# A change to a kernel

A Trainium2 kernel in Tile. Each change is traced through the code before it is run; then its result is given, and at the end why.

## The inputs

From the reference program:

~~~python
kernel_name = 'mk_decoder_preln_d2_seqx_r8_7d9336'
~~~

The reference program's inputs, by name, type and shape:

~~~text
x: float32 [4, 256, 256]
itok_BxS_13_99985: int32 [4, 256]
ctx_2048: float32 [4, 256, 256]
L0_attn_w_qkv: float32 [256, 768]
L0_attn_w_out: float32 [256, 256]
L0_attn_decay_param: float32 [16]
L0_ffn_W_up: float32 [1024, 256]
L0_ffn_b_up: float32 [1024]
L0_ffn_W_down: float32 [128, 1024]
L0_ffn_b_down: float32 [128]
L0_ffn_W_q: float32 [1024, 128]
L0_ffn_keys: float32 [8, 45, 2, 64]
L0_ffn_down_embed: float32 [2048, 128]
L0_ffn_up_embed: float32 [2048, 256]
L1_attn_conv_w: float32 [3, 256, 192]
L1_attn_conv_b: float32 [192]
L1_attn_wq: float32 [64, 8, 64]
L1_attn_bq: float32 [8, 64]
L1_attn_wk: float32 [64, 8, 64]
L1_attn_bk: float32 [8, 64]
L1_attn_wv: float32 [64, 8, 64]
L1_attn_bv: float32 [8, 64]
L1_attn_wo: float32 [8, 64, 64]
L1_attn_bo: float32 [64]
L1_attn_proj_w: float32 [64, 256]
L1_attn_proj_b: float32 [256]
L1_xattn_Wq: float32 [256, 256]
L1_xattn_bq: float32 [256]
L1_xattn_Wkv: float32 [256, 512]
L1_xattn_bkv: float32 [512]
L1_xattn_Wp: float32 [256, 256]
L1_xattn_bp: float32 [256]
L1_ffn_gate_w: float32 [16, 256]
L1_ffn_bias: float32 [16]
L1_ffn_shared_w1: float32 [176, 256]
L1_ffn_shared_w3: float32 [176, 256]
L1_ffn_shared_w2: float32 [256, 176]
L1_ffn_w1: float32 [16, 176, 256]
L1_ffn_w3: float32 [16, 176, 256]
L1_ffn_w2: float32 [16, 256, 176]
~~~

## The kernel

This version passes the check below. Parts that the changes do not touch are left out, as marked.

~~~python
import math
from contextlib import ExitStack
from types import SimpleNamespace
import numpy as np
import concourse.bass as bass
import concourse.tile as tile
from concourse import mybir
from concourse.masks import make_identity
F32 = mybir.dt.float32
BF16 = mybir.dt.bfloat16
I32 = mybir.dt.int32
U32 = mybir.dt.uint32
U8 = mybir.dt.uint8
AF = mybir.ActivationFunctionType
ALU = mybir.AluOpType
AX = mybir.AxisListType
PSUM = bass.MemoryType.PSUM
P = 128
D = 256
NT = 8
T = NT * P
NB = 4
EPS = 1e-5
ROUND = 12582912.0
VOCAB, NTE = 12500, 4
PH, PK, NKEY, PD = 8, 8, 45, 128
PM, PN = 64, 32
PQ = 16
AH, AW, ABLK = 8, 64, 16
XH, XD, UN = 16, 16, 6
NE, EI = 16, 176
GROUPS = ((0, 1, 2, 3, 4, 5), (6, 7))
NG, GMAX = len(GROUPS), 6
NSL = [2 * len(g) + NE - 1 for g in GROUPS]
MOST = (16, 11)
NQ = 8
EH = EI - P
N = T // NB
def bc(ap, axis, n):
    shape = list(ap.shape)
    shape.insert(axis, n)
    return ap.unsqueeze(axis).to_broadcast(shape)
class Clock:
    HOP = 0.15
    def __init__(self, nc):
        self.free = dict.fromkeys(("tensor", "scalar", "vector", "gpsimd", "sync"), 0.0)
        self.t = self.end = 0.0
        self.last = None
        for name in self.free:
            setattr(self, name, self._Engine(self, name, getattr(nc, name)))
    class _Engine:
        def __init__(self, clock, name, engine):
            self.clock, self.name, self.engine = clock, name, engine
        def __getattr__(self, op):
            emit = getattr(self.engine, op)
            def timed(*args, **kw):
                out = args[0] if args else kw["out"]
                self.clock.note(self.name, op, out, args, kw)
                return emit(*args, **kw)
            return timed
    def note(self, engine, op, out, args, kw):
        if engine == "sync":
            return
        n = math.prod(out.shape[1:])
        src = args[1] if len(args) > 1 and hasattr(args[1], "shape") else kw.get("in_", out)
        late = 0.0
        if engine == "tensor":
            held, moved = (args[1], args[2]) if op == "matmul" else (args[1], args[1])
            turns = 1 if moved.dtype != F32 else 4 if op == "matmul" else 2
            m = math.prod(held.shape[1:])
            cost = max(turns * n, turns * m if turns > 1 else 60) / 2100.0
            if m <= 64:
                cost *= 0.5
            late = 0.2
        elif engine == "scalar":
            cost = 0.2 + n * 0.00083 + (0.2 if "accum_out" in kw else 0)
        elif op == "indirect_dma_start":
            cost = 1.25
        elif engine == "gpsimd":
            cost = 0.3 + n * (0.0022 if op == "tensor_tensor" else 0.0008 if op == "memset" else 0.0012)
        elif op in ("max", "max_index", "tensor_reduce"):
            src = args[1] if op != "max_index" else args[2]
            cost = 0.15 + 0.00104 * math.prod(src.shape[1:]) + (0.09 if op == "max_index" else 0)
        elif op == "reciprocal":
            cost = 0.1 + 0.0064 * n
        elif op == "tensor_tensor_scan":
            cost = 0.16 + 0.0022 * n
        else:
            quick = op in ("tensor_scalar", "tensor_copy") and src.space != PSUM
            cost = 0.15 + (0.00054 if quick else 0.00104) * n
        self.cost = cost
        if self.last not in (None, engine):
            self.t = self.end + self.HOP
        start = max(self.free[engine], self.t)
        self.free[engine] = start + cost
        self.end = max(self.end, start + cost + late)
        self.last = engine
    def when(self, engine):
        return min(self.free["scalar"], self.free["vector"]) if engine == "either" else self.free[engine]
    def leave(self, out, src, scale=None, bias=None):
        n = math.prod(out.shape[1:])
        now = max(self.t, self.end)
        if max(now, self.free["scalar"]) + 0.2 + n * 0.00083 <= max(now, self.free["vector"]) + 0.15 + n * 0.00104:
            if scale is None and bias is None:
                self.scalar.copy(out, src)
            else:
                func = AF.Copy if bias is None else AF.Identity
                self.scalar.activation(out, src, func, **{k: v for k, v in (("scale", scale), ("bias", bias)) if v is not None})
        elif scale is None and bias is None:
            self.vector.tensor_copy(out, src)
        else:
            v, op = (scale, ALU.mult) if bias is None else (bias, ALU.add)
            self.vector.tensor_scalar(out, src, v, None, op)
    def weave(self, streams):
        live = self.live = list(streams)
        while live:
            able = []
            for s in live:
                t = s.t
                engine, wait = s.wait
                if wait is not None:
                    at = wait()
                    if at is None:
                        continue
                    t = max(t, at)
                able.append((max(t, self.when(engine)), t, s))
            _, t, s = min(able, key=lambda x: (x[0] - x[2].lead, x[2].rank, x[1]))
            self.now = s
            self.t = self.end = t
            self.last = None
            try:
                s.wait = next(s.gen)
            except StopIteration:
                live.remove(s)
                s.done = self.end
            s.t = self.end + self.HOP
    def fork(self, *gens):
        made = [Stream(g, (self.now.lead, self.now.rank), self.end + self.HOP) for g in gens]
        self.live.extend(made)
        yield "vector", lambda: max(s.done for s in made) if all(s.done is not None for s in made) else None
    def begin(self, gen):
        self.live.append(Stream(gen, (self.now.lead, self.now.rank), self.end + self.HOP))
        yield "gpsimd", None
class Stream:
    def __init__(self, gen, order=(0.0, 5), start=0.0):
        (self.lead, self.rank), self.gen, self.t, self.done = order, gen, start, None
        self.wait = "vector", None
class Banks:
    def __init__(self, clock, items):
        self.clock, self.free, self.held, self.leaving = clock, {i: 0.0 for i in items}, {}, set()
    def ready(self, n=1):
        return lambda: None if len(self.free) < n else sorted(self.free.values())[n - 1]
    def take(self, shape, dtype=F32):
        while not self.free:
            yield "tensor", self.ready()
        item = min(self.free, key=self.free.get)
        self.clock.t = max(self.clock.t, self.free.pop(item))
        pool, tag = item
        t = pool.tile(shape, dtype, name=tag.rstrip("0123456789"), tag=tag)
        self.held[id(t)] = item, t
        return t
    def several(self, n, shape, dtype=F32):
        while len(self.free) < n:
            yield "tensor", self.ready(n)
        made = []
        for _ in range(n):
            made.append((yield from self.take(shape, dtype)))
        return made
    def give(self, t):
        item, _ = self.held.pop(id(t))
        if item in self.leaving:
            self.leaving.remove(item)
        else:
            self.free[item] = self.clock.end
    def leave(self, items):
        self.leaving = {i for i in items if i not in self.free}
        for i in items:
            self.free.pop(i, None)
class Sets:
    def __init__(self, clock, n):
        self.clock, self.free = clock, dict.fromkeys(range(n), 0.0)
    def take(self):
        while not self.free:
            yield "tensor", lambda: min(self.free.values()) if self.free else None
        k = min(self.free, key=self.free.get)
        self.clock.t = max(self.clock.t, self.free.pop(k))
        return k
    def give(self, k):
        self.free[k] = self.clock.end
def decoder(ctx, tc, a, out):
    nc = tc.nc
    ck = Clock(nc)
    te_, ve_, se_, ge_ = ck.tensor, ck.vector, ck.scalar, ck.gpsimd
    base = ctx.enter_context(tc.tile_pool(name="base", bufs=1))
    dram = ctx.enter_context(tc.tile_pool(name="dram", bufs=1, space=bass.MemoryType.DRAM))
    front_ctx = ctx.enter_context(ExitStack())
    keep_ctx = ctx.enter_context(ExitStack())
    attend_ctx = ctx.enter_context(ExitStack())
    work_ctx = ctx.enter_context(ExitStack())
    late_ctx = ctx.enter_context(ExitStack())
    unit_ctx = ctx.enter_context(ExitStack())
    fin_ctx = ctx.enter_context(ExitStack())
    held_ctx = ctx.enter_context(ExitStack())
    A = SimpleNamespace(turned=None, scored=None, folded=None, cleared=[], spare=[], planned={}, mapped={}, loaded=None)
    wa = front_ctx.enter_context(tc.tile_pool(name="wa", bufs=1, side="right"))
    def load(pool, name, shape, view=None, dtype=F32):
        s = pool.tile(shape, dtype, name="w_" + name, tag="w_" + name)
        nc.sync.dma_start(s, a[name] if view is None else view)
        return s
    def rows(name):
        return a[name].rearrange("(k p) n -> p k n", p=P)
    xt = [base.tile([P, D], F32, name=f"x{t}", tag=f"x{t}") for t in range(NT)]
    def load_x(b):
        for t in (2 * b, 2 * b + 1):
            nc.sync.dma_start(xt[t], a["x"][t * P:(t + 1) * P, :])
    load_x(0)
    w_qkv = load(wa, "w_qkv", [P, 2, 3 * D], rows("w_qkv"))
    decay_in = load(wa, "decay", [P, 2])
    load_x(1)
    w_out = load(wa, "w_out", [P, 2, D], rows("w_out"))
    tok = load(wa, "tok", [P, NT], dtype=I32)
# ... lines 222 to 224 left out
    kvw = kv_ctx.enter_context(tc.tile_pool(name="kvw", bufs=1))
# ... lines 226 to 236 left out
    ident = base.tile([P, P], F32, name="ident", tag="ident")
    make_identity(nc, ident)
    identb = base.tile([P, P], BF16, name="identb", tag="identb")
    make_identity(nc, identb)
    iota16 = base.tile([P, NE], F32, name="iota16", tag="iota16")
    nc.gpsimd.iota(iota16, pattern=[[1, NE]], base=0, channel_multiplier=0,
                   allow_small_or_imprecise_dtypes=True)
    headones = wa.tile([P, P // XD, XD], F32, name="headones", tag="headones")
# ... lines 245 to 249 left out
    lower = base.tile([P, P], BF16, name="lower", tag="lower")
# ... lines 251 to 253 left out
    ones = base.tile([P, P], BF16, name="ones", tag="ones")
    nc.gpsimd.memset(ones, 1.0)
    iotat = base.tile([P, max(NSL)], F32, name="iotat", tag="iotat")
    nc.gpsimd.iota(iotat, pattern=[[1, max(NSL)]], base=0, channel_multiplier=0,
                   allow_small_or_imprecise_dtypes=True)
    iotar = base.tile([P, P], BF16, name="iotar", tag="iotar")
    nc.gpsimd.iota(iotar, pattern=[[1, P]], base=0, channel_multiplier=0, allow_small_or_imprecise_dtypes=True)
    rown = base.tile([P, 1], F32, name="rown", tag="rown")
    nc.gpsimd.iota(rown, pattern=[[0, 1]], base=0, channel_multiplier=1, allow_small_or_imprecise_dtypes=True)
    tilen = base.tile([P, GMAX * 2], F32, name="tilen", tag="tilen")
    nc.gpsimd.iota(tilen, pattern=[[1, GMAX], [0, 2]], base=0, channel_multiplier=0,
                   allow_small_or_imprecise_dtypes=True)
    sv = base.tile([P, 2], F32, name="sv", tag="sv")
    mhalf = base.tile([P, 2], F32, name="mhalf", tag="mhalf")
    nc.vector.memset(mhalf, -0.5)
    row64 = base.tile([P, 1], F32, name="row64", tag="row64")
    nc.vector.tensor_copy(row64, rown)
    nc.vector.tensor_scalar(row64[PM:P], row64[PM:P], float(PM), None, ALU.subtract)
    iotam = base.tile([P, PM], F32, name="iotam", tag="iotam")
    nc.gpsimd.iota(iotam, pattern=[[1, PM]], base=0, channel_multiplier=0, allow_small_or_imprecise_dtypes=True)
    fr = front_ctx.enter_context(tc.tile_pool(name="fr", bufs=1, side="right"))
    psum_ctx = ctx.enter_context(ExitStack())
    score_ctx = ctx.enter_context(ExitStack())
    psp = psum_ctx.enter_context(tc.tile_pool(name="psp", bufs=1, space=PSUM))
    bank_ctx = ctx.enter_context(ExitStack())
    psf = bank_ctx.enter_context(tc.tile_pool(name="psf", bufs=1, space=PSUM))
    kept, passed = [(psp, f"f{i}") for i in range(3)], [(psf, f"f{i}") for i in range(3, 7)]
    bank = Banks(ck, kept + passed)
    both = psp.tile([P, 2, D], F32, name="accs", tag="accs")
    accs = [both[:, i] for i in range(2)]
    nc.vector.memset(both, 0.0)
    def layernorm_T(pool, sfx, bank, tiles, dst, col0=0, store=None):
        fine = sfx[0] in "lr"
        n = len(tiles)
        mv = pool.tile([P, n, 2], F32, name="ln_mv", tag="ln_mv" + sfx)
        for i, t in enumerate(tiles):
            st = pool.tile([P, 6], F32, name="ln_st", tag="ln_st" + sfx, bufs=2)
# ... lines 291 to 294 left out
        ve = pool.tile([P, n], F32, name="ln_ve", tag="ln_ve" + sfx)
        ve_.tensor_scalar(ve, mv[:, :, 1], EPS, None, ALU.add)
        rstd = pool.tile([P, n], F32, name="ln_rstd", tag="ln_rstd" + sfx)
        ge_.tensor_tensor(rstd, ve, mhalf[:, 0:n], ALU.pow)
        yield "vector", None
        nmr = pool.tile([P, n], F32, name="ln_nmr", tag="ln_nmr" + sfx)
# ... lines 301 to 303 left out
        for i, t in enumerate(tiles):
            xn = pool.tile([P, D], F32, name="ln_xn", tag="ln_xn" + sfx, bufs=2)
# ... lines 306 to 320 left out
    dec = wa.tile([P, 2], F32, name="dec", tag="dec")
# ... lines 322 to 324 left out
    tokf = wa.tile([P, NT], F32, name="tokf", tag="tokf")
    nc.vector.tensor_copy(tokf, tok)
    ge = wa.tile([P, NTE + 1, NT], F32, name="ge", tag="ge")
# ... lines 328 to 331 left out
    emask = wa.tile([P, NTE, NT], F32, name="emask", tag="emask")
    nc.vector.tensor_tensor(emask, ge[:, 0:NTE, :], ge[:, 1:NTE + 1, :], ALU.subtract)
    nc.vector.tensor_scalar(emask, emask, 0.5, None, ALU.mult)
    M = SimpleNamespace(at=None)
    rowsT, mdram, picked, known, hTs_, hready, dense_, added = {}, {}, {}, {}, {}, {}, {}, {}
    fronts_left = [NB]
    def front(b):
        tiles = (2 * b, 2 * b + 1)
        o_ = str(b % 2)
        def t2(shape, name):
            return fr.tile(shape, F32, name=name, tag="f2" + o_, bufs=6)
        def own(shape, dtype, name, bufs=1):
            return fr.tile(shape, dtype, name=name, tag=name + o_, bufs=bufs)
        def brief(shape, dtype, name):
            return fr.tile(shape, dtype, name=name, tag=name)
# ... lines 347 to 455 left out
        hT = hTs_[b] = M.pool.tile([P, N], F32, name="hT", tag="hT", bufs=2)
# ... lines 457 to 485 left out
        def choose(i, t):
# ... lines 487 to 527 left out
            mdram[t] = dram.tile([P, PH * PK], U8, name=f"mdram{t}", tag=f"mdram{t}")
# ... lines 529 to 548 left out
        rowsT[b] = M.pool.tile([P, 3, 2, 64], F32, name="rowsT", tag="rowsT", bufs=2)
        se_.copy(rowsT[b], tq)
        bank.give(tq)
        known[b] = ck.end
        fronts_left[0] -= 1
        yield "vector", None
    summed, wide, chosen, drawn = {}, {}, {}, set()
    halves = (slice(0, 64), slice(64, 128))
    def tables():
        yield "vector", lambda: kv_done[0] if kv_done else None
        kv_ctx.close()
        M.pool = mix_ctx.enter_context(tc.tile_pool(name="mix", bufs=1))
        M.dt = load(M.pool, "dt", [P, PN, PM])
        M.ut = M.pool.tile([P, PN // 2, D], F32, name="w_ut", tag="w_ut")
# ... lines 563 to 565 left out
        M.zt = M.pool.tile([P, 64, 2, PN], F32, name="zt", tag="zt")
        M.parts = M.pool.tile([P, PQ, 2, 2, PN], F32, name="parts", tag="parts")
# ... lines 568 to 571 left out
        M.at = ck.end
# ... lines 573 to 592 left out
    def mixing(k, step):
        def fetch(j):
            b, c = j // 4, j % 4
            idx = M.pool.tile([P, 2 * PQ, PH * PK], U8, name="idx", tag=f"idx{k}")
            for i in range(2):
                src = mdram[2 * b + i][c * 32:(c + 1) * 32, :].rearrange("(o t) k -> o (t k)", o=1)
                nc.sync.dma_start(idx[halves[i]].rearrange("p t k -> p (t k)"), src.to_broadcast([64, 32 * PH * PK]))
            return idx, ck.end + 3.0
        held = None
        for j in range(k, NB * 4, step):
            b, c = j // 4, j % 4
            yield "vector", lambda: known.get(b)
            idx, landed = held or fetch(j)
            rT = rowsT[b][:, :, :, c * PQ:(c + 1) * PQ]
            turned = rT.rearrange("p j i q -> p j q i")
            jj = M.pool.tile([P, PQ, 2, PN], F32, name="jj", tag=f"jj{k}")
            ve_.tensor_tensor(jj, bc(bc(iotam[:, :PN], 1, 2), 1, PQ), bc(turned[:, 1], 3, PN), ALU.is_equal)
            yield "vector", None
            ways = []
            for i in range(2):
                aa = M.pool.tile([P, PQ, PM], F32, name="aa", tag=f"aa{k}{i}")
# ... lines 614 to 619 left out
            for h in range(2):
                for u in range(2):
                    (ge_ if h else ve_).tensor_scalar(ats[h][:, u], ix[:, h, u], row64, None, ALU.is_equal)
                yield "tensor", None
            held = fetch(j + step) if (j + step) // 4 in known else None
            sp = yield from bank.several(2, [P, PQ // 2, 2, PN])
            w = M.pool.tile([P, PQ, 2], F32, name="wq", tag=f"wq{k}")
# ... lines 627 to 636 left out
            for h in range(2):
# ... lines 638 to 640 left out
                bank.give(sp[h])
            ve_.tensor_tensor(w, w, turned[:, 2], ALU.mult)
            yield "scalar", None
            th = M.pool.tile([P, PQ, 2], F32, name="tq", tag=f"tq{k}")
# ... lines 645 to 653 left out
            if ("w", b) not in wide:
                wide["w", b] = M.pool.tile([P, 2, PN // 2, P], F32, name="ww", tag="ww")
# ... lines 656 to 675 left out
    def blend():
        for b in range(NB):
# ... lines 678 to 685 left out
            for i in range(2):
                t = 2 * b + i
                ve_.tensor_tensor(xt[t], acc[i], xt[t], ALU.add)
                bank.give(acc[i])
                added[t] = ck.end
            yield "vector", None
    def quantise(pool, src, scale, tag, k=0):
        v = src.rearrange("p i (h d) -> p (i h) d", d=XD)
        s = (pool if tag == "k" else A.keep).tile([P, 2 * XH], F32, name="qs_" + tag, tag=f"qs_{tag}{k}", bufs=2)
# ... lines 695 to 698 left out
        r = pool.tile([P, 2 * XH], F32, name="qr", tag=f"qr{k}")
# ... lines 700 to 711 left out
    KV = SimpleNamespace()
    kv_done = []
    def keys_values():
        fr = kvw
        vi = kvw.tile([P, NT, D], BF16, name="vi", tag="vi")
        KV.kdram = dram.tile([P, 8, T], BF16, name="kdram", tag="kdram")
        KV.vdram = dram.tile([P, NT, D], BF16, name="vdram", tag="vdram")
        k3 = fr.tile([P, 2 * XH, 4, XD], BF16, name="k3", tag="k3")
        nc.gpsimd.memset(k3, 0.0)
        for b in range(NB):
# ... lines 722 to 727 left out
            k1 = fr.tile([P, 2, D], F32, name="k1", tag="k1")
# ... lines 729 to 742 left out
            kb = fr.tile([P, 8, N], BF16, name="kb", tag="kb", bufs=2)
# ... lines 744 to 752 left out
        for c in range(2):
            v1 = fr.tile([P, T], F32, name="v1", tag="v1")
# ... lines 755 to 765 left out
            rv = fr.tile([P, 1], F32, name="rv", tag="rv", bufs=2)
# ... lines 767 to 770 left out
            vb = fr.tile([P, T], BF16, name="vb", tag="vb")
# ... lines 772 to 783 left out
    def turn():
        yield "vector", lambda: None if fronts_left[0] else max(known.values())
        front_ctx.close()
        A.keep = keep_ctx.enter_context(tc.tile_pool(name="keep", bufs=1, side="right"))
        wb = attend_ctx.enter_context(tc.tile_pool(name="wb", bufs=1, side="right"))
        A.conv_w = load(wb, "conv_w", [P, 2, 3 * 192], rows("conv_w"))
        A.conv_bqk = load(wb, "conv_bqk", [P, 1])
        A.conv_bv = load(wb, "conv_bv", [AW, 1])
        A.wqk = load(wb, "wqk", [P, 2, AH * AW])
        A.bq = load(wb, "bq", [P, 4])
        A.bk = load(wb, "bk", [P, 4])
        A.bq8 = wb.tile([P, 4], F32, name="bq8", tag="bq8")
        A.wo = load(wb, "wo", [P, 4, AW], rows("wo"))
        A.wvo = wb.tile([P, AH, AW], F32, name="wvo", tag="wvo")
        A.bo = load(wb, "bo", [AW, 1])
        A.proj_w = load(wb, "proj_w", [P, D])
        A.wq = load(wb, "wq", [P, 2, D], rows("wq"))
        A.bq_b = load(wb, "bxq", [P, D], a["bxq"].to_broadcast([P, D]))
        cmask = wb.tile([P, P // ABLK, ABLK], F32, name="cmask", tag="cmask")
# ... lines 803 to 807 left out
        A.mask = wb.tile([P, 2, ABLK], F32, name="mask", tag="mask")
# ... lines 809 to 812 left out
        A.work = work_ctx.enter_context(tc.tile_pool(name="work", bufs=1, side="right"))
        A.turned, A.L = [None, None], []
        def stream_memory(pool, k):
            L = SimpleNamespace(k=k, pool=pool)
            L.vT = pool.tile([P, N], F32, name="vT", tag=f"vT{k}")
            L.xp = pool.tile([P, 2, N + 2], F32, name="xp", tag=f"xp{k}")
            L.mT = [pool.tile([P, P], F32, name="mT", tag=f"mT{k}{i}") for i in range(2)]
            L.qh = pool.tile([P, 2, 4, N], F32, name="qh", tag=f"qh{k}")
# ... lines 821 to 825 left out
            A.L.append(L)
            A.turned[k] = ck.end
        A.pT = [A.work.tile([P, AH, P], F32, name="pT", tag=f"pT{i}") for i in range(2)]
        nc.sync.dma_start(A.pT[1], a["wvT"])
        stream_memory(A.work, 0)
        yield "gpsimd", None
        A.q3 = A.work.tile([P, 2 * XH, 4, XD], BF16, name="q3", tag="q3")
        ge_.memset(A.q3.rearrange("p h j d -> p (h j d)").bitcast(F32), 0.0)
        A.sets, A.turns = Sets(ck, 2), Sets(ck, 1)
# ... lines 835 to 843 left out
        A.folded = ck.end
        yield "gpsimd", None
        stream_memory(A.work, 1)
        yield "vector", lambda: added.get(NT - 1)
        bank.leave(passed)
        yield "vector", lambda: None if bank.leaving else ck.end
        bank_ctx.close()
        mix_ctx.close()
        A.ps = score_ctx.enter_context(tc.tile_pool(name="ps", bufs=1, space=PSUM))
        A.sc = Banks(ck, [(A.ps, "sc0"), (A.ps, "sc1")])
        wd = late_ctx.enter_context(tc.tile_pool(name="wd", bufs=1))
        A.rt = late_ctx.enter_context(tc.tile_pool(name="rt", bufs=1))
        A.re = late_ctx.enter_context(tc.tile_pool(name="re", bufs=1))
        A.late = unit_ctx.enter_context(tc.tile_pool(name="late", bufs=1))
        KV.kT = A.late.tile([P, 8, T], BF16, name="kT", tag="kT")
        KV.vi = A.late.tile([P, NT, D], BF16, name="vi", tag="vi")
# ... lines 860 to 863 left out
        A.qT = [A.late.tile([P, 2, 8, P], BF16, name="qT", tag=f"qT{i}") for i in range(NQ)]
        A.wp = load(wd, "wp", [P, 2, D], rows("wp"))
        A.bp_b = load(wd, "bp", [P, D], a["bp"].to_broadcast([P, D]))
        A.gate = load(wd, "gate", [P, 2, NE], rows("gate"))
        A.gbias = load(wd, "gbias", [P, NE], a["gbias"].to_broadcast([P, NE]))
        A.s13 = load(wd, "s13", [P, 2, 2 * EI], rows("s13"))
        A.s2a = load(wd, "s2a", [P, D])
        A.s2b = load(wd, "s2b", [P, D])
        A.junk = wd.tile([P, T], BF16, name="junk", tag="junk")
        A.oh = wd.tile([P, NT, 2, NE], F32, name="oh6", tag="oh6")
        A.top = wd.tile([P, NT, 2], F32, name="top", tag="top")
        A.hT = wd.tile([P, 2, P], F32, name="hT6", tag="hT6")
        ge_.memset(A.hT, 0.0)
        A.gsel = wd.tile([P, NT, 2], F32, name="gsel", tag="gsel")
        A.rank = wd.tile([P, NT, NE], F32, name="rank", tag="rank")
        A.took = wd.tile([P, NT, NE], BF16, name="took", tag="took")
        A.prior = wd.tile([P, NG, GMAX + 1, NE], BF16, name="prior", tag="prior")
        ge_.memset(A.prior[:, :, 0, :], 0.0)
        A.one16 = wd.tile([P, NE], F32, name="one16", tag="one16")
        ge_.memset(A.one16, 1.0)
        zero = wd.tile([P, D], F32, name="zero", tag="zero")
        ge_.memset(zero, 0.0)
        for g, y in enumerate(ys):
            nc.sync.dma_start(y[MOST[g] * P:, :].rearrange("(n p) d -> p n d", p=P), bc(zero, 1, NSL[g] + 1 - MOST[g]))
        A.slot, A.smap, A.te, A.count = ([wd.tile([P, n[g]], I32, name=name, tag=f"{name}{g}") for g in range(NG)]
                                         for name, n in (("slot", [2 * len(g) for g in GROUPS]), ("smap", NSL),
                                                         ("te", NSL), ("count", [1] * NG)))
        A.scored = ck.end
        for q in A.qT:
            yield "gpsimd", None
            ge_.memset(q.rearrange("p o c q -> p (o c q)").bitcast(F32), 0.0)
            A.cleared.append(ck.end)
        yield "tensor", lambda: max(qready.values()) if len(qready) == NT and len(A.spare) == NB else None
        work_ctx.close()
        attend_ctx.close()
        we = held_ctx.enter_context(tc.tile_pool(name="we", bufs=1, side="right"))
        A.w13 = we.tile([P, NE, 2, 2 * EI], F32, name="w13", tag="w13")
        A.w2a = we.tile([P, NE, D], F32, name="w_w2a", tag="w_w2a")
        A.w2b = we.tile([EH, NE, D], F32, name="w_w2b", tag="w_w2b")
# ... lines 903 to 905 left out
        A.loaded = ck.end + 30.0
        yield "vector", None
    qready, nunits, crossed = {}, dict.fromkeys(range(NT), 0), {}
    QT, SQ, NSQ, DSQ, SUMS = {}, {}, {}, {}, {}
    def local_attention(b, L):
        tiles = (2 * b, 2 * b + 1)
# ... lines 912 to 921 left out
        qk = work.tile([P, N], F32, name="qk", tag=f"qk{L.k}")
# ... lines 923 to 927 left out
        kh = work.tile([P, 4, N], F32, name="kh", tag=f"kh{L.k}")
# ... lines 929 to 947 left out
        def within(i, t):
# ... lines 949 to 954 left out
            vo = A.work.tile([P, AH, AW], F32, name="vo", tag=f"vo{own}")
# ... lines 956 to 965 left out
            pr = A.work.tile([P, AH, 32], F32, name="pr", tag=f"pr{own}")
            ve_.tensor_tensor(pr, psc, bc(A.mask.rearrange("p g j -> p (g j)"), 1, AH), ALU.add)
            bank.give(psc)
            nm = A.work.tile([P, AH], F32, name="nm", tag=f"nm{own}")
# ... lines 970 to 975 left out
            sm = A.work.tile([P, AH], F32, name="sm", tag=f"sm{own}")
# ... lines 977 to 1005 left out
        q1 = work.tile([P, 2, D], F32, name="q1", tag=f"q1{L.k}")
# ... lines 1007 to 1011 left out
        nsq = A.keep.tile([P, 2 * XH], F32, name="nsq", tag=f"nsq{L.k}", bufs=2)
        ve_.tensor_scalar(nsq, sq, -1.0, None, ALU.mult)
        dsq = A.keep.tile([P, 2 * XH], F32, name="dsq", tag=f"dsq{L.k}", bufs=2)
# ... lines 1015 to 1018 left out
        for i, t in enumerate(tiles):
            yield "tensor", lambda: (summed.get(("x", t - NQ)) if t >= NQ else A.cleared[t] if t < len(A.cleared) else None)
            tp = yield from bank.take([P, 8, P], BF16)
            for c in range(8):
# ... lines 1023 to 1029 left out
            SUMS[t] = A.late.tile([P, XH], F32, name="sums", tag="sums", bufs=NT)
            qready[t] = ck.end
            yield "vector", None
        A.turns.give(own)
        A.spare.append(b)
    def locals_(k):
        for b in range(k, NB, 2):
            yield "vector", lambda: (None if A.turned is None or A.turned[k] is None or 2 * b + 1 not in added
                                     else max(A.turned[k], added[2 * b + 1]))
            yield from local_attention(b, A.L[k])
    def units(k, n):
        work = A.late
        for j in range(k, NT * XH, n):
            t, h = j // XH, j % XH
            yield "tensor", lambda: qready.get(t)
            o, c = h % 2, h // 2
            psc = yield from A.sc.take([P, T])
# ... lines 1047 to 1050 left out
            nb = work.tile([P, 1], F32, name="nb", tag=f"nb{k}")
# ... lines 1052 to 1054 left out
            e = work.tile([P, T], U8, name="e", tag=f"e{k}")
# ... lines 1056 to 1066 left out
            qqT = work.tile([P, 8, P], BF16, name="qqT", tag=f"qqT{k}")
# ... lines 1068 to 1075 left out
    def cross_out():
        yield "vector", lambda: A.scored
        work = A.rt
        for t in range(NT):
            yield "vector", lambda: qready.get(t)
            ve_.tensor_tensor(xt[t], xt[t], A.bp_b, ALU.add)
            yield "vector", lambda: summed.get(("x", t))
            ve_.reciprocal(SUMS[t], SUMS[t])
            ao = work.tile([P, D], F32, name="ao", tag="ao")
            ve_.tensor_tensor(ao.rearrange("p (h d) -> p h d", d=XD),
                              accs[t % 2].rearrange("p (h d) -> p h d", d=XD), bc(SUMS[t], 2, XD), ALU.mult)
            if t + 2 < NT:
                ve_.memset(accs[t % 2], 0.0)
            summed["o", t] = ck.end
            yield "tensor", None
            tpo = yield from bank.take([P, 2, P])
            for c in range(2):
                te_.transpose(tpo[:, c, :], ao[:, c * P:(c + 1) * P], ident)
            yield "scalar", None
            aoT = work.tile([P, 2, P], F32, name="aoT", tag="aoT")
            for c in range(2):
                ck.leave(aoT[:, c, :], tpo[:, c, :], scale=sv[:, c:c + 1])
                yield "either", None
            bank.give(tpo)
            yield "tensor", None
            po = yield from bank.take([P, D])
            for c in range(2):
                te_.matmul(po, aoT[:, c, :], A.wp[:, c, :], start=(c == 0), stop=(c == 1))
            yield "vector", None
            ve_.tensor_tensor(xt[t], po, xt[t], ALU.add)
            bank.give(po)
            crossed[t] = ck.end
    xs = [dram.tile([len(ts) * P, D], F32, name="xs", tag=f"xs{g}") for g, ts in enumerate(GROUPS)]
    ys = [dram.tile([(n + 1) * P, D], F32, name="ys", tag=f"ys{g}") for g, n in enumerate(NSL)]
    where = {t: (g, i) for g, ts in enumerate(GROUPS) for i, t in enumerate(ts)}
    ready, doing, shared_ = {}, {}, set()
    def route(t):
        g, at = where[t]
        work, oh, gsel, rank, took, prior = A.rt, A.oh[:, t], A.gsel[:, t], A.rank, A.took, A.prior[:, g]
        xnT = work.tile([P, 2, P], F32, name="xnT6", tag="xnT6", bufs=2)
# ... lines 1116 to 1120 left out
        sg = work.tile([P, NE], F32, name="sg", tag="sg", bufs=2)
# ... lines 1122 to 1126 left out
        rt = work.tile([P, NE], F32, name="rt", tag="rt")
        ve_.tensor_tensor(rt, sg, A.gbias, ALU.add)
        m8 = work.tile([P, 8], F32, name="m8", tag="m8")
        ve_.max(m8, rt)
        i8 = work.tile([P, 8], U32, name="i8", tag="i8")
# ... lines 1132 to 1144 left out
    def shared():
        for t in range(NT):
            yield "vector", lambda: ready[t][2] if t in ready else None
            work, oh, gs = A.rt, A.oh[:, t], A.gsel[:, t]
            xnT, sg, _ = ready[t]
            sw = work.tile([P, 2, NE], F32, name="sw", tag="sw")
            ve_.tensor_tensor(sw, bc(iota16, 1, 2), bc(A.top[:, t], 2, NE), ALU.is_equal)
            ve_.tensor_tensor(sw, sw, bc(sg, 1, 2), ALU.mult)
            ve_.tensor_reduce(gs, sw, AX.X, ALU.add)
            ws = work.tile([P, 1], F32, name="ws", tag="ws")
            ve_.tensor_tensor(ws, gs[:, 0:1], gs[:, 1:2], ALU.add)
            ve_.reciprocal(ws, ws)
            ve_.tensor_scalar(gs, gs, ws, None, ALU.mult)
            yield "tensor", None
            ph = yield from bank.take([P, 2, EI])
            for k in range(2):
                te_.matmul(ph.rearrange("p j n -> p (j n)"), xnT[:, k, :], A.s13[:, k, :], start=(k == 0), stop=(k == 1))
            doing[t] = ck.end
            yield "scalar", None
            hd = work.tile([P, EI], F32, name="hd6", tag="hd6")
            se_.activation(hd, ph[:, 0, :], AF.Tanh, scale=0.5)
            yield "vector", None
            ve_.scalar_tensor_tensor(hd, hd, 1.0, ph[:, 0, :], ALU.add, ALU.mult)
            ve_.tensor_tensor(hd, hd, ph[:, 1, :], ALU.mult)
            bank.give(ph)
            yield "tensor", None
            tp = yield from bank.take([P, 2, P])
            te_.transpose(tp[:, 0, :], hd[:, 0:P], ident)
            te_.transpose(tp[0:EH, 1, :], hd[:, P:EI], ident)
            yield "scalar", None
            hT = A.hT
            se_.copy(hT[:, 0], tp[:, 0])
            se_.copy(hT[0:EH, 1], tp[0:EH, 1])
            bank.give(tp)
            yield "tensor", None
            py = yield from bank.take([P, D])
            te_.matmul(py, hT[:, 0, :], A.s2a, start=True, stop=False)
            te_.matmul(py, hT[:, 1, :], A.s2b, start=False, stop=True)
            yield "vector", None
            ve_.scalar_tensor_tensor(xt[t], py, 0.5, xt[t], ALU.mult, ALU.add)
            bank.give(py)
            shared_.add(t)
            yield "vector", None
    def routes():
        for t in range(NT):
            yield "vector", lambda: None if t not in crossed or t > 1 and t - 2 not in doing else max(
                crossed[t], doing.get(t - 2, 0.0))
            yield from route(t)
            if t == GROUPS[where[t][0]][-1]:
                yield from plan(where[t][0])
    def plan(g):
        work, most, nsl, n = A.rt, MOST[g], NSL[g], len(GROUPS[g])
        tiles = slice(GROUPS[g][0], GROUPS[g][-1] + 1)
        pcn = yield from bank.take([P, NE])
        te_.matmul(pcn, ones, A.prior[:, g, n, :], start=True, stop=True)
        yield "vector", None
        nti = work.tile([P, NE], I32, name="nti", tag="nti")
# ... lines 1202 to 1204 left out
        ntf = work.tile([P, NE], F32, name="ntf", tag="ntf")
        ve_.tensor_copy(ntf, nti)
        last = work.tile([P, NE], F32, name="last", tag="last")
        ve_.tensor_tensor_scan(last, A.one16, ntf, 0.0, ALU.mult, ALU.add)
        base_ = work.tile([P, NE], F32, name="base_", tag="base_")
# ... lines 1210 to 1216 left out
        slotf = work.tile([P, n * 2], F32, name="slotf", tag=f"slotf{n}")
        ve_.tensor_reduce(slotf, oh.rearrange("p t j e -> p (t j) e"), AX.X, ALU.add)
        slot = A.slot[g]
        ve_.tensor_copy(slot, slotf)
        yield "vector", None
        place = work.tile([P, 2, n * 2], I32, name="place", tag=f"place{n}")
        ve_.tensor_scalar(place[:, 0, :], slot, P - 1, None, ALU.bitwise_and)
        ve_.tensor_scalar(place[:, 1, :], slot, 7, None, ALU.logical_shift_right)
        placef = work.tile([P, 2, n * 2], F32, name="placef", tag=f"placef{n}")
        ve_.tensor_copy(placef, place)
        ident_ = work.tile([P, n * 2, 2, nsl], BF16, name="ident_", tag=f"ident_{n}")
# ... lines 1228 to 1232 left out
        for tj in range(n * 2):
            ohs = work.tile([P, P], BF16, name="ohs", tag="ohs", bufs=4)
# ... lines 1235 to 1238 left out
        part0 = work.tile([P, nsl], F32, name="part0", tag=f"part{n}")
# ... lines 1240 to 1243 left out
        A.mapped[g] = ck.end
        yield "vector", None
        past = work.tile([P, nsl, NE], F32, name="past", tag=f"past{n}")
        ve_.tensor_tensor(past, bc(iotat[:, :nsl], 2, NE), bc(last, 1, nsl), ALU.is_ge)
        tef = work.tile([P, nsl], F32, name="tef", tag=f"tef{n}")
        ve_.tensor_reduce(tef, past, AX.X, ALU.add)
        ve_.tensor_scalar(A.te[g], tef, float(NE - 1), None, ALU.min)
        A.planned[g] = ck.end
        yield "vector", None
        ve_.tensor_scalar(A.count[g], last[:, NE - 1:NE], float(most), 0.0, ALU.subtract, ALU.max)
        if g:
            ve_.tensor_tensor(A.count[g], A.count[g - 1], A.count[g], ALU.max)
        yield "vector", None
    stored, left = {}, [MOST[g] for g in range(NG)]
    def expert_of(g, i):
        return nc.values_load(A.te[g][0:1, i:i + 1], engines=[mybir.EngineType.PE], min_val=0, max_val=NE - 1,
                              skip_runtime_bounds_check_because="a count, limited to the last expert above")
    def fetch_rows(g, i, xr):
        ge_.indirect_dma_start(out=xr, out_offset=None, in_=xs[g],
                               in_offset=bass.IndirectOffsetOnAxis(ap=A.smap[g][:, i:i + 1], axis=0))
    def routed(g, i, work, k, xr, landed):
        yield "tensor", lambda: None if g not in A.planned else max(A.planned[g], A.loaded, landed)
        tp = yield from bank.take([P, 2, P])
        for c in range(2):
            te_.transpose(tp[:, c, :], xr[:, c * P:(c + 1) * P], ident)
        yield "either", None
        xrT = work.tile([P, 2, P], F32, name="xrT", tag=f"xrT{k}")
        ck.leave(xrT, tp)
        bank.give(tp)
        yield "tensor", None
        e = expert_of(g, i)
        ph = yield from bank.take([P, 2, EI])
        for c in range(2):
            te_.matmul(ph.rearrange("p j n -> p (j n)"), xrT[:, c, :], A.w13[:, bass.ds(e, 1), c, :],
                       start=(c == 0), stop=(c == 1))
        yield "scalar", None
        hd = work.tile([P, EI], F32, name="rhd", tag=f"rhd{k}")
        se_.activation(hd, ph[:, 0, :], AF.Tanh, scale=0.5)
        yield "vector", None
        ve_.scalar_tensor_tensor(hd, hd, 1.0, ph[:, 0, :], ALU.add, ALU.mult)
        ve_.tensor_tensor(hd, hd, ph[:, 1, :], ALU.mult)
        bank.give(ph)
        yield "tensor", None
        tp = yield from bank.take([P, 2, P])
        te_.transpose(tp[:, 0, :], hd[:, 0:P], ident)
        te_.transpose(tp[0:EH, 1, :], hd[:, P:EI], ident)
        yield "either", None
        hT = work.tile([P, 2, P], F32, name="rhT", tag=f"rhT{k}")
        ck.leave(hT[:, 0, :], tp[:, 0, :])
        ck.leave(hT[0:EH, 1, :], tp[0:EH, 1, :])
        bank.give(tp)
        yield "tensor", None
        py = yield from bank.take([P, D])
        te_.matmul(py, hT[:, 0, :], A.w2a[:, bass.ds(e, 1), :], start=True, stop=False)
        te_.matmul(py, hT[0:EH, 1, :], A.w2b[:, bass.ds(e, 1), :], start=False, stop=True)
        yield "either", None
        yr = work.tile([P, D], F32, name="ryr", tag=f"ryr{k}")
        ck.leave(yr, py, scale=0.5)
        bank.give(py)
        nc.sync.dma_start(ys[g][i * P:(i + 1) * P, :], yr)
        left[g] -= 1
        if left[g] == 0:
            stored[g] = ck.end + 3.0
    def beside(k, n):
        for g in range(NG - 1):
            yield "gpsimd", lambda: None if g not in A.mapped or A.loaded is None else A.mapped[g]
            for i in range(k, MOST[g], n):
                yield "gpsimd", None
                xr = A.re.tile([P, D], F32, name="xr", tag=f"xr{k}")
                fetch_rows(g, i, xr)
                yield from routed(g, i, A.re, k, xr, ck.end + 3.0)
    def ending():
        g = NG - 1
        yield "gpsimd", lambda: summed.get(("o", NT - 1))
        unit_ctx.close()
        A.fin = fin_ctx.enter_context(tc.tile_pool(name="fin", bufs=1))
        score_ctx.close()
        pse = psum_ctx.enter_context(tc.tile_pool(name="pse", bufs=1, space=PSUM))
        for i in range(4):
            bank.free[pse, f"f{3 + i}"] = ck.end
        yield "gpsimd", lambda: A.mapped.get(g)
        for i in range(MOST[g]):
            xr = A.fin.tile([P, D], F32, name="xr", tag=f"xre{i}")
            fetch_rows(g, i, xr)
            yield from ck.begin(routed(g, i, A.fin, f"e{i % 4}", xr, ck.end + 3.0))
    def gather(g, t, j, work, tag, slot):
        yg = work.tile([P, D], F32, name="yg", tag=tag)
        ge_.indirect_dma_start(out=yg, out_offset=None, in_=ys[g],
                               in_offset=bass.IndirectOffsetOnAxis(ap=slot[:, 2 * t + j:2 * t + j + 1], axis=0))
        return yg
    def combine():
        for g, ts in enumerate(GROUPS):
            yield "gpsimd", lambda: stored.get(g)
            yield "gpsimd", lambda: None if any(t not in shared_ for t in ts) or g == NG - 2 and NG - 1 not in A.mapped else 0.0
            work, held = (A.re, []) if g < NG - 1 else (A.fin, [])
            for i, t in enumerate(ts):
                for j in range(2):
                    held.append((t, j, gather(g, i, j, work, f"yg{i % 2}{j}", A.slot[g]), ck.end + 3.0))
                    yield "gpsimd", None
                if i % 2 or t == ts[-1]:
                    for t_, j, yg, landed in held:
                        yield "vector", lambda: landed
                        ve_.scalar_tensor_tensor(xt[t_], yg, A.gsel[:, t_, j:j + 1], xt[t_], ALU.mult, ALU.add)
                        if j:
                            nc.sync.dma_start(out[t_ * P:(t_ + 1) * P, :], xt[t_])
                    held = []
                    yield "gpsimd", None
    def chain(*gens):
        for g in gens:
            yield from g
    def follow(b):
        if b >= 2:
            yield "vector", lambda: known.get(b - 2)
        yield from front(b)
    def after_turn(gen, *args):
        yield "vector", lambda: A.scored
        yield from gen(*args)
    with tc.manual_schedule(engines={mybir.EngineType.PE, mybir.EngineType.Activation, mybir.EngineType.DVE, mybir.EngineType.Pool}):
        lead = dict(front=(1.85, 0.2, 0.22, 0.3), begin=(0.0, 5.0, 10.0, 80.0), keys=1.2, dense=0.85,
                    blend=-0.82, mixing=(0.6, 0.53), local=(0.7, 0.6), units=0.66, out=0.43, shared=0.72,
                    route=0.66, ending=0.7, combine=0.0, routed=0.71, turn=0.99)
        rank = dict(front=(0, 9, 2, 4), keys=7, dense=1, blend=8, mixing=(5, 8), local=(7, 7), units=3,
                    out=0, routed=3, shared=0, route=8, turn=6, ending=2, combine=9)
        one = lambda k, i=None: (lead[k], rank[k]) if i is None else (lead[k][i], rank[k][i])
        ck.weave([*[Stream(follow(b), one("front", b), lead["begin"][b]) for b in range(NB)],
                  Stream(keys_values(), one("keys")), Stream(dense(), one("dense")), Stream(blend(), one("blend")),
                  *[Stream(mixing(k, 2), one("mixing", k)) for k in range(2)],
                  Stream(tables(), one("turn")), Stream(turn(), one("turn")),
                  *[Stream(locals_(k), one("local", k)) for k in range(2)],
                  *[Stream(after_turn(units, k, UN), one("units")) for k in range(UN)],
                  Stream(cross_out(), one("out")), Stream(routes(), one("route")), Stream(shared(), one("shared")),
                  *[Stream(beside(k, 2), one("routed")) for k in range(2)],
                  Stream(ending(), one("ending")), Stream(combine(), one("combine"))])
    fin_ctx.close()
    psum_ctx.close()
    extra = nc.values_load(A.count[NG - 1][0:1, 0:1], min_val=0, max_val=max(NSL),
                           skip_runtime_bounds_check_because="what a sum of tile counts has over its static part")
    work = ctx.enter_context(tc.tile_pool(name="work_c", bufs=2))
    ps = ctx.enter_context(tc.tile_pool(name="ps_c", bufs=2, space=PSUM))
    with tc.If(extra > 0, preferred_fallthrough_block=False):
        for g, ts in enumerate(GROUPS):
            for i in range(MOST[g], NSL[g]):
                e = expert_of(g, i)
                xr = work.tile([P, D], F32, name="xr", tag="xr")
                nc.gpsimd.indirect_dma_start(out=xr, out_offset=None, in_=xs[g],
                                             in_offset=bass.IndirectOffsetOnAxis(ap=A.smap[g][:, i:i + 1], axis=0))
                tp = ps.tile([P, 2, P], F32, name="tp", tag="tp")
                for c in range(2):
                    nc.tensor.transpose(tp[:, c, :], xr[:, c * P:(c + 1) * P], ident)
                xrT = work.tile([P, 2, P], F32, name="xrT", tag="xrT")
                nc.vector.tensor_copy(xrT, tp)
                ph = ps.tile([P, 2, EI], F32, name="ph", tag="ph")
                for c in range(2):
                    nc.tensor.matmul(ph.rearrange("p j n -> p (j n)"), xrT[:, c, :], A.w13[:, bass.ds(e, 1), c, :],
                                     start=(c == 0), stop=(c == 1))
                hd = work.tile([P, EI], F32, name="hd", tag="hd")
                nc.scalar.activation(hd, ph[:, 0, :], AF.Tanh, scale=0.5)
                nc.vector.scalar_tensor_tensor(hd, hd, 1.0, ph[:, 0, :], ALU.add, ALU.mult)
                nc.vector.tensor_tensor(hd, hd, ph[:, 1, :], ALU.mult)
                tp = ps.tile([P, 2, P], F32, name="tp", tag="tp")
                nc.tensor.transpose(tp[:, 0, :], hd[:, 0:P], ident)
                nc.tensor.transpose(tp[0:EH, 1, :], hd[:, P:EI], ident)
                hT = work.tile([P, 2, P], F32, name="hT", tag="hT")
                nc.scalar.copy(hT[:, 0, :], tp[:, 0, :])
                nc.vector.tensor_copy(hT[0:EH, 1, :], tp[0:EH, 1, :])
                py = ps.tile([P, D], F32, name="py", tag="py")
                nc.tensor.matmul(py, hT[:, 0, :], A.w2a[:, bass.ds(e, 1), :], start=True, stop=False)
                nc.tensor.matmul(py, hT[0:EH, 1, :], A.w2b[:, bass.ds(e, 1), :], start=False, stop=True)
                yr = work.tile([P, D], F32, name="yr", tag="yr")
                nc.scalar.mul(yr, py, 0.5)
                nc.sync.dma_start(ys[g][i * P:(i + 1) * P, :], yr)
            n = 2 * len(ts)
            later = work.tile([P, 2, n], F32, name="later", tag="later")
            nc.vector.tensor_scalar(later[:, 0], A.slot[g], float(MOST[g] * P), None, ALU.is_ge)
            nc.vector.tensor_scalar(later[:, 1], A.slot[g], float(NSL[g] * P), None, ALU.subtract)
            nc.vector.tensor_tensor(later[:, 0], later[:, 0], later[:, 1], ALU.mult)
            late = work.tile([P, n], I32, name="late", tag="late")
            nc.vector.tensor_scalar(late, later[:, 0], float(NSL[g] * P), None, ALU.add)
            for i, t in enumerate(ts):
                for j in range(2):
                    yg = work.tile([P, D], F32, name="yg", tag="yg")
                    nc.gpsimd.indirect_dma_start(
                        out=yg, out_offset=None, in_=ys[g],
                        in_offset=bass.IndirectOffsetOnAxis(ap=late[:, 2 * i + j:2 * i + j + 1], axis=0))
                    nc.vector.scalar_tensor_tensor(xt[t], yg, A.gsel[:, t, j:j + 1], xt[t], ALU.mult, ALU.add)
                nc.sync.dma_start(out[t * P:(t + 1) * P, :], xt[t])
def layout(i):
    f = {k: np.asarray(v) for k, v in i.items()}
    cols = lambda v, n: v.reshape(n, -1).T
    r = {}
    r["x"] = f["x"].reshape(T, D)
    r["tok"] = cols(f["itok_BxS_13_99985"].reshape(-1), NT)
    r["ctxT"] = f["ctx_2048"].reshape(T, D).T
    r["w_qkv"] = f["L0_attn_w_qkv"]
    r["w_out"] = f["L0_attn_w_out"]
    r["decay"] = cols(np.repeat(f["L0_attn_decay_param"], D // 16), 2)
    r["w_up"] = f["L0_ffn_W_up"].T
    r["b_up"] = cols(f["L0_ffn_b_up"], 8)
    r["w_down"] = f["L0_ffn_W_down"].T
    r["b_down"] = f["L0_ffn_b_down"].reshape(PD, 1)
    r["w_q"] = f["L0_ffn_W_q"].T
    keys = np.zeros((P, 8, 2 * NKEY), f["L0_ffn_keys"].dtype)
    for c in range(8):
        for o in range(2):
            keys[o * 64:(o + 1) * 64, c, o * NKEY:(o + 1) * NKEY] = \
                f["L0_ffn_keys"][2 * (c % 4) + o, :, c // 4, :].T
    r["keys"] = keys
    r["dt"] = f["L0_ffn_down_embed"].reshape(PM, PN, PD).transpose(2, 1, 0)
    r["ut"] = f["L0_ffn_up_embed"]
    r["conv_w"] = f["L1_attn_conv_w"].transpose(1, 0, 2).reshape(D, 3 * 192)
    r["conv_bqk"] = f["L1_attn_conv_b"][:128].reshape(P, 1)
    r["conv_bv"] = f["L1_attn_conv_b"][128:].reshape(AW, 1)
# ... lines 1456 to 1483 left out
    r["s2a"], r["s2b"] = s2[0:P], below(s2[P:EI])
    return {k: np.ascontiguousarray(v) for k, v in r.items()}
def build(arrays):
    import concourse.bacc as bacc
    nc = bacc.Bacc("TRN2", target_bir_lowering=False, num_devices=1)
    a = {k: nc.dram_tensor(f"in_{k}", v.shape, mybir.dt.from_np(v.dtype), kind="ExternalInput").ap()
         for k, v in arrays.items()}
    out = nc.dram_tensor("out_0", (T, D), F32, kind="ExternalOutput").ap()
    with tile.TileContext(nc) as tc, ExitStack() as ctx:
        decoder(ctx, tc, a, out)
    return nc
def kernel(**inputs):
    from concourse.bass_utils import run_bass_kernel_spmd as run
    arrays = layout(inputs)
    nc = build(arrays)
    r = run(nc, [{f"in_{k}": v for k, v in arrays.items()}], core_ids=[0])
    return r.results[0]["out_0"].reshape(NB, T // NB, D)
~~~

## The check

Each version is built for the chip and then run in the instruction-level simulator with its race detector on. The run must end, and the outputs must be finite and agree with the reference within bounds. A version can fail by a data race, a semaphore race, a deadlock, NaN or inf, wrong values, a read of memory that it has not written, or a refusal by the build. The simulator fills memory that was never written with NaN and refuses most reads of bytes that still belong to an earlier tile. Tile gives a tile its slot at its first write; tiles of one tag take their slots in the order in which the code first writes them, while other ready work may be reordered; a deadlock over slots is found when the kernel is built.

## Change 1, to the kernel above

~~~diff
--- before.py
+++ after.py
@@ -29,10 +29,10 @@
 AH, AW, ABLK = 8, 64, 16
 XH, XD, UN = 16, 16, 6
 NE, EI = 16, 176
-GROUPS = ((0, 1, 2, 3, 4, 5), (6, 7))
-NG, GMAX = len(GROUPS), 6
+GROUPS = ((0, 1, 2, 3, 4), (5, 6, 7))
+NG, GMAX = len(GROUPS), 5
 NSL = [2 * len(g) + NE - 1 for g in GROUPS]
-MOST = (16, 11)
+MOST = (15, 12)
 NQ = 8
 EH = EI - P
 N = T // NB
@@ -140,7 +140,6 @@
         yield "vector", lambda: max(s.done for s in made) if all(s.done is not None for s in made) else None
     def begin(self, gen):
         self.live.append(Stream(gen, (self.now.lead, self.now.rank), self.end + self.HOP))
-        yield "gpsimd", None
 class Stream:
     def __init__(self, gen, order=(0.0, 5), start=0.0):
         (self.lead, self.rank), self.gen, self.t, self.done = order, gen, start, None
@@ -1322,10 +1321,18 @@
         for i in range(4):
             bank.free[pse, f"f{3 + i}"] = ck.end
         yield "gpsimd", lambda: A.mapped.get(g)
+        got = {}
+        def lane(k):
+            for i in range(k, MOST[g], 4):
+                yield "tensor", lambda: got[i][1] if i in got else None
+                yield from routed(g, i, A.fin, f"e{k}", *got[i])
         for i in range(MOST[g]):
             xr = A.fin.tile([P, D], F32, name="xr", tag=f"xre{i}")
             fetch_rows(g, i, xr)
-            yield from ck.begin(routed(g, i, A.fin, f"e{i % 4}", xr, ck.end + 3.0))
+            got[i] = xr, ck.end + 3.0
+            if i < 4:
+                ck.begin(lane(i))
+            yield "gpsimd", None
     def gather(g, t, j, work, tag, slot):
         yg = work.tile([P, D], F32, name="yg", tag=tag)
         ge_.indirect_dma_start(out=yg, out_offset=None, in_=ys[g],
~~~

### Trace

1. The diff, hunk by hunk.
- Constants: `GROUPS` becomes five tiles and three tiles, `GMAX` 5, `MOST` (15, 12), so `NSL` goes from [27, 19] to [25, 21]. Touched: shapes of `xs`, `ys`, `iotat`, `tilen`, `A.prior`, `A.slot`, `A.smap`, `A.te`, the tags in `plan`, the number of `xre{i}` tiles, the loops of the `tc.If` tail.
- `Clock.begin`: the `yield` goes; `begin` is now a plain function.
- `ending`: `got` and `lane(k)` are added; four lanes run `routed` for i = k, k+4, k+8 with tags `xrTe{k}`, `rhde{k}`, `rhTe{k}`, `ryre{k}` in `A.fin`; the fetch loop yields by itself. No explicit semaphore is touched.

2. Do the shapes follow the new groups? `xs` has 640 and 384 rows; `ys` has 26·128 and 22·128 rows. `iotat` is [P, 25], read as `iotat[:, :nsl]` with nsl 25 and 21. `A.prior` has `GMAX + 1` = 6 entries and is read at `A.prior[:, g, n, :]` with n = 5 and n = 3, both inside. `tilen` holds 10 columns for n·2 = 10 and 6. `slotf{n}`, `place{n}`, `past{n}` and `ident_{n}` carry n in the tag, 5 and 3, so they stay distinct. Lines of `route` and `plan` that use `at`, `tilen` and `smap`, and any caller of `begin` outside `ending`, are left out; the printed code holds one caller.

3. Does `NSL` still bound the expert tiles? Group 0 has 640 tokens, 1280 choices, 10 full tiles plus at most 15 from padding: 25. Group 1 has 768 choices: 6 + 15 = 21. Slot values reach at most 25·128 = 3200, exact in fp32. The token index inside a group shrinks for group 0 and reaches tile 2 for group 1, below the earlier maximum of 5.

4. What if the inputs need more tiles than `MOST`? With 16 experts all in use a group needs at least 16 tiles, above 15 and 12, so the `tc.If(extra > 0)` tail may well run. The same count exceeds the old 11 for group 1, so either the tail ran already or the routing uses fewer experts. The tail must therefore be right for both groups. `A.count[g]` is `max(last - most, 0)` and group 1 takes the maximum with group 0, so either overflow enters the block.

5. The tail with the new numbers. The zero fill `y[MOST[g] * P:, :]` covers `NSL[g] + 1 - MOST[g]` blocks: 11 for group 0 (blocks 15 to 25) and 10 for group 1 (blocks 12 to 21), equal to the rows that remain. `combine` thus adds zero for a slot at or above `MOST[g] * P`. The tail computes blocks 15 to 24 and 12 to 20. `late` equals the slot where slot ≥ `MOST[g] * P`, and `NSL[g] * P` otherwise, which is block 25 or 21, zeroed and never overwritten. Each choice is added once. Blocks 0 to `MOST[g]`−1 are all stored by `routed` before `stored[g]` is set, so no gather meets unwritten rows.

6. `beside` with `MOST[0]` = 15: k = 0 runs 0, 2, …, 14 (eight), k = 1 runs 1, …, 13 (seven); `left[0]` counts 15 down to 0. Group 0 is now mapped after tile 4, but `beside` also waits on `A.loaded is None`, so `A.w13` exists before `routed` names it.

7. `combine` with odd groups. Group 0: i = 0, 1 fill `yg00`, `yg01`, `yg10`, `yg11` and flush at i = 1; i = 2, 3 likewise; i = 4 takes `yg00`, `yg01` and flushes through `t == ts[-1]`. Group 1: i = 0, 1 flush, i = 2 (t = 7) flushes on the same clause. Each tag's readers are emitted before the tag is allocated again. `slot[:, 2 * t + j]` receives the local i: at most column 9 of 10 and 5 of 6. Every tile 0 to 7 is stored to `out` at j = 1. Group 0 also waits for `NG - 1 in A.mapped`, which `routes` sets without depending on `combine`.

8. `begin` without its yield. `ck.begin(lane(i))` now appends at the call, while `self.now` is the `ending` stream; the `yield "gpsimd", None` moved into the loop. A new stream starts with `wait = "vector", None`, enters `lane`, and yields its wait. The lambda closes over the lane's own `i`, unchanged while the lane is suspended.

9. The lanes by hand. Trip i = 0: `xre0` is fetched, `got[0]` set, lane 0 begun. Trips 1 to 3 begin lanes 1 to 3. Trips 4 to 11 only fetch. Lane 0 runs 0, 4, 8; lane 1 runs 1, 5, 9; lane 3 runs 3, 7, 11: twelve calls, `left[1]` reaches 0. `*got[i]` supplies `xr, landed`. Can `weave` find `able` empty? A lane waiting on `got[i]` leaves `ending` runnable with wait `None`. In `routed`, `A.planned[1]` is set by `plan` one yield after `A.mapped[1]`. `max(A.planned[g], A.loaded, landed)` needs `A.loaded` set: `unit_ctx.close()` follows the last attention output, which needs all `qready`; `turn` then waits on `len(A.spare) == NB` too, met right after the last `qready`, well before route and plan of tile 7.

10. Can shared tags block on a slot? Within a lane, `xrT` of i = 4 is written by `ck.leave(xrT, tp)` after all of i = 0 was emitted, including its matmuls on `xrT`, the transposes of `hd`, and the `dma_start` reading `yr`. Each one-slot tag therefore sees write, reads, next write in code order, and every wait points backward in emission order. Lanes use different tags. The fetches go to twelve separate tags, so the GpSimd queue waits on no lane.

11. PSUM. Each `routed` holds one bank at a time and gives it back before the next `take`. Four lanes, two `beside` streams and `shared` draw on three kept banks plus four `pse` banks; a stream without a bank waits on `ready()` while holders progress. Operands and engines inside `routed` are unchanged; the `indirect_dma_start` stays on GpSimd with an SBUF destination.

12. Space. `A.fin` gains `xre11`, 1 KiB per partition, and is opened after `unit_ctx.close()` freed `A.late`, whose `kT` alone is 16 KiB. In `A.rt`, `ident_` goes from 12·2·27·2 + 4·2·19·2 = 1600 bytes to 10·2·25·2 + 6·2·21·2 = 1504; `past` from (27 + 19)·64 to (25 + 21)·64, equal. The total cannot be formed; growth is small. Registers from `expert_of` in `routed` number 15 + 12, as 16 + 11 before, with at most four alive in the lanes.

13. Weighing. No printed line gives a fault. The riskiest new accesses are the rewrite of `xrTe{k}` across a lane's trips, closed by `yield from routed(...)` finishing one i before the next begins, and the odd last tile in `combine`, closed by `t == ts[-1]`. The residual doubt lies in the omitted lines of `plan` and `route`. The version is expected to pass.

Verdict before the run: it passes the check (chance of passing: 85 in 100).

### Result

The version passed the check.

## Why change 1 passed

A near version deadlocked:

~~~text
DeadlockException: Deadlock detected!
Tile xrT_9903 (needed by I-9904, InstTensorCopy from kernel.py::59) is waiting for a slot of tag 'xrTe2' of pool 'fin' (bufs=1); all of that tag's slots are held by xrT_9859.
If the tiles on a line above must be live at the same time, raise bufs= for their tag or give some of them another tag.
  line 1499, in kernel: nc = build(arrays)
  line 1493, in build: with tile.TileContext(nc) as tc, ExitStack() as ctx:
~~~

From that version to this one:

~~~diff
--- before.py
+++ after.py
@@ -141,5 +141,4 @@
     def begin(self, gen):
         self.live.append(Stream(gen, (self.now.lead, self.now.rank), self.end + self.HOP))
-        yield "gpsimd", None
 class Stream:
     def __init__(self, gen, order=(0.0, 5), start=0.0):
@@ -1323,8 +1322,16 @@
             bank.free[pse, f"f{3 + i}"] = ck.end
         yield "gpsimd", lambda: A.mapped.get(g)
+        got = {}
+        def lane(k):
+            for i in range(k, MOST[g], 4):
+                yield "tensor", lambda: got[i][1] if i in got else None
+                yield from routed(g, i, A.fin, f"e{k}", *got[i])
         for i in range(MOST[g]):
             xr = A.fin.tile([P, D], F32, name="xr", tag=f"xre{i}")
             fetch_rows(g, i, xr)
-            yield from ck.begin(routed(g, i, A.fin, f"e{i % 4}", xr, ck.end + 3.0))
+            got[i] = xr, ck.end + 3.0
+            if i < 4:
+                ck.begin(lane(i))
+            yield "gpsimd", None
     def gather(g, t, j, work, tag, slot):
         yg = work.tile([P, D], F32, name="yg", tag=tag)
@@ -1375,5 +1382,4 @@
                   *[Stream(beside(k, 2), one("routed")) for k in range(2)],
                   Stream(ending(), one("ending")), Stream(combine(), one("combine"))])
-    print("EV", "known",[round(known[b]) for b in range(4)],"T1",[round(x) for x in A.turned], "T2",round(A.scored), "q",[round(v) for k,v in sorted(qready.items())], "c",[round(v) for k,v in sorted(crossed.items())], "added",[round(added[t]) for t in range(8)], "planned", A.planned)
     fin_ctx.close()
     psum_ctx.close()
~~~

The risk is the one-slot tags of pool `fin`, shared by twelve `routed` calls. The message shows the wait: with `bufs=1`, the new tile of `xrTe2` needs the slot that xrT_9859 still holds, and a slot is released only after all accesses to its tile.

The near version began all twelve calls as separate streams with `f"e{i % 4}"`, so i = 2, 6 and 10 shared `xrTe2` with no order between them. `routed` yields between `ck.leave(xrT, tp)` and the matmuls that read `xrT`, so a later stream's copy (I-9904, for xrT_9903) could be emitted before the readers of xrT_9859. That copy then waits for the slot, and work emitted behind it on its engine presumably waits too under `tc.manual_schedule`; no printed line states this. The message does not name the edge that closes the cycle. Likely the older stream's `bank.take([P, 2, EI])` got the bank released by `bank.give(tp)` after the blocked copy, or one whose reader stands behind that copy.

In this version `lane(k)` runs `yield from routed(g, i, A.fin, f"e{k}", *got[i])` for i = k, k+4, k+8 in turn. All readers of a tag's tile are emitted before the next tile of that tag, so slot waits point backward. `begin` loses its `yield` because it is now called plainly.

The same shared tags stood in the passing kernel with `MOST` (16, 11). No line ordered them there; likely the order `weave` picked for those constants avoided the overlap.

On a chip. No chip run of this version is shown, and a pass in the simulator leaves that open.

The trace in hindsight. Step 10 decided it, and its reason, that a lane emits all readers of a tile before the tag's next write, rules out the fault the near version met on `xrTe2`. One clause there is false: "the GpSimd queue waits on no lane". The twelve fetches do not, but the six `gather` DMAs of group 1 read `ys[g]` and wait for the lanes' stores; they are emitted after `stored.get(g)`, so the wait points backward. Step 11's claim that the engines inside `routed` are unchanged is not established: `ck.leave` picks ScalarE or VectorE from the modelled clock, which the new emission order moves. Either engine may read PSUM, so the choice is legal both ways. The counts of steps 2, 3, 5, 6, 7 and 12 recompute correctly. Step 2 rested on left-out lines of `route` and `plan`, step 9 on a guess that `A.loaded` is set in time, step 12 on an unformed total; the pass settles these for the tested inputs. Whether the `tc.If` tail ran is not shown.

To carry over. Where interleaved generator streams under a manual schedule share a tag with one slot, check that a line emits all readers of one tile before the next tile of that tag is written; a change of group sizes or trip counts can reorder streams that nothing chains.
